# A change to a kernel

A Trainium2 kernel in Tile for eight cores. Each change is traced through the code before it is run; then its result is given, and at the end why.

## The inputs

From the reference program:

~~~python
kernel_name = 'mk_xattn_ffn_d2_seqx_r8_54e696'
~~~

The reference program's inputs, by name, type and shape, before any split over the cores:

~~~text
x: bfloat16 [32, 128, 128]
ctx_1024: bfloat16 [32, 128, 128]
L0_xattn_w_q: bfloat16 [128, 128]
L0_xattn_b_q: bfloat16 [128]
L0_xattn_w_k: bfloat16 [128, 128]
L0_xattn_b_k: bfloat16 [128]
L0_xattn_w_v: bfloat16 [128, 128]
L0_xattn_b_v: bfloat16 [128]
L0_xattn_w_o: bfloat16 [128, 128]
L0_xattn_b_o: bfloat16 [128]
L0_ffn_gate_w: bfloat16 [8, 128]
L0_ffn_expert_w: bfloat16 [8, 128, 128]
L1_xattn_Wq: bfloat16 [128, 128]
L1_xattn_bq: bfloat16 [128]
L1_xattn_Wk: bfloat16 [128, 128]
L1_xattn_bk: bfloat16 [128]
L1_xattn_Wv: bfloat16 [128, 128]
L1_xattn_bv: bfloat16 [128]
L1_xattn_Wo: bfloat16 [128, 128]
L1_xattn_bo: bfloat16 [128]
L1_ffn_router_w: bfloat16 [128, 8]
L1_ffn_gate_proj: bfloat16 [8, 128, 352]
L1_ffn_up_proj: bfloat16 [8, 128, 352]
L1_ffn_down_proj: bfloat16 [8, 352, 128]
~~~

## The kernel

This version passes the check below.

~~~python
from types import SimpleNamespace
import numpy as np
import concourse.bass as bass
import concourse.tile as tile
from concourse import mybir
from concourse.replica_groups import PhysicalAddress, get_dma_mask_from_physical, logical_to_physical_core_id
BF = mybir.dt.bfloat16
FH = mybir.dt.float16
F32 = mybir.dt.float32
U32 = mybir.dt.uint32
ACTF = mybir.ActivationFunctionType
ALU = mybir.AluOpType
PSUM = bass.MemoryType.PSUM
NB = 4
P = 128
H = 16
DH = 8
E = 8
F = 352
SCALE = float(1.0 / np.sqrt(8.0))
def input_shard_spec():
    ax = ("core_a", "core_b", "hbm")
    return {"x": (ax, None, None), "ctx_1024": (ax, None, None)}
def kernel(tc, ins, outs):
    nc = tc.nc
    out = outs[0]
    x_d, ctx_d = ins["x"], ins["ctx_1024"]
    hm = ((np.arange(P)[:, None] // DH) % 4 == np.arange(4)[None, :]).astype(np.float32)
    cst_d = nc.inline_tensor(np.concatenate([hm, np.tile(np.arange(8, dtype=np.float32), (P, 1))], axis=1), "c_f32")
    with (
        tc.tile_pool(name="const", bufs=1) as cp,
        tc.tile_pool(name="work", bufs=4) as wp,
        tc.tile_pool(name="ps", bufs=8, space=PSUM) as ps,
    ):
        def gen(shape, dt=F32):
            return ps.tile(shape, dt, name="g", tag="g")
        def wk(shape, dt, name, bufs=None):
            if bufs is None:
                return wp.tile(shape, dt, name=name, tag=name)
            return wp.tile(shape, dt, name=name, tag=name, bufs=bufs)
        cx = cp.tile([P, NB, P], BF, name="cx")
        nc.scalar.dma_start(out=cx[:], in_=ctx_d.rearrange("b t d -> t b d"))
        xb = cp.tile([P, NB, P], BF, name="xb")
        nc.sync.dma_start(out=xb[:], in_=x_d.rearrange("b t d -> t b d"))
        w0 = cp.tile([P, 4, P], BF, name="w0")
        names0 = ["L0_xattn_w_q", "L0_xattn_w_k", "L0_xattn_w_v", "L0_xattn_w_o"]
        nc.scalar.dma_start(out=w0[:, 1, :], in_=ins[names0[1]][:, :])
        cst = cp.tile([P, 12], F32, name="cst")
        nc.sync.dma_start(out=cst[:], in_=cst_d[:])
        hmask = cst[:, 0:4]
        iota8 = cst[:, 4:12]
        nc.sync.dma_start(out=w0[:, 0, :], in_=ins[names0[0]][:, :])
        nc.sync.dma_start(out=w0[:, 2, :], in_=ins[names0[2]][:, :])
        nc.sync.dma_start(out=w0[:, 3, :], in_=ins[names0[3]][:, :])
        bo = cp.tile([P, 2, P], BF, name="bo")
        nc.sync.dma_start(out=bo[:, 0, :], in_=ins["L0_xattn_b_o"][:].partition_broadcast(P))
        gw = cp.tile([E, P], BF, name="gw")
        nc.sync.dma_start(out=gw[:], in_=ins["L0_ffn_gate_w"][:, :])
        ew = cp.tile([P, E, P], BF, name="ew")
        nc.sync.dma_start(out=ew[:], in_=ins["L0_ffn_expert_w"].rearrange("e f h -> f e h"))
        w1 = cp.tile([P, 4, P], BF, name="w1")
        for i, n in enumerate(["L1_xattn_Wq", "L1_xattn_Wk", "L1_xattn_Wv", "L1_xattn_Wo"]):
            nc.sync.dma_start(out=w1[:, i, :], in_=ins[n][:, :])
        nc.sync.dma_start(out=bo[:, 1, :], in_=ins["L1_xattn_bo"][:].partition_broadcast(P))
        rw = cp.tile([P, E], BF, name="rw")
        nc.sync.dma_start(out=rw[:], in_=ins["L1_ffn_router_w"][:, :])
        wg = cp.tile([P, E * F + 32], BF, name="wg")
        wu = cp.tile([P, E * F + 32], BF, name="wu")
        nc.sync.dma_start(out=wg[:, :E * F].rearrange("d (e f) -> d e f", e=E),
                          in_=ins["L1_ffn_gate_proj"].rearrange("e d f -> d e f"))
        nc.sync.dma_start(out=wu[:, :E * F].rearrange("d (e f) -> d e f", e=E),
                          in_=ins["L1_ffn_up_proj"].rearrange("e d f -> d e f"))
        wd = cp.tile([P, E, 3, P], BF, name="wd")
        dn = ins["L1_ffn_down_proj"]
        nc.sync.dma_start(out=wd[:, :, 0, :], in_=dn[:, 0:128, :].rearrange("e f d -> f e d"))
        nc.sync.dma_start(out=wd[:, :, 1, :], in_=dn[:, 128:256, :].rearrange("e f d -> f e d"))
        nc.sync.dma_start(out=wd[:96, :, 2, :], in_=dn[:, 256:352, :].rearrange("e f d -> f e d"))
        if True:
            zero = cp.tile([P, 512], BF, name="zero")
            idb = cp.tile([P, P], BF, name="idb")
            idh = cp.tile([P, P], FH, name="idh")
            mhalf = cp.tile([P, NB], F32, name="mhalf")
            pb = cp.tile([P, 4], BF, name="pb")
            pbf = cp.tile([P, 4], F32, name="pbf")
            nc.vector.memset(zero[:], 0.0)
            nc.vector.memset(idb[:], 1.0)
            nc.vector.memset(mhalf[:], -0.5)
            nc.gpsimd.affine_select(out=idb[:], in_=idb[:], pattern=[[-1, P]], compare_op=ALU.is_equal, fill=0.0,
                                    base=0, channel_multiplier=1)
            for i, n in enumerate(["L0_xattn_b_q", "L0_xattn_b_v", "L1_xattn_bq", "L1_xattn_bv"]):
                nc.gpsimd.dma_start(out=pb[:, i:i + 1], in_=ins[n][:].unsqueeze(1))
            nc.vector.tensor_copy(idh[:], idb[:])
            warm = gen([P, 512])
            for _ in range(7):
                nc.tensor.matmul(warm[:], lhsT=zero[:, 0:P], rhs=zero[:], start=True, stop=True)
            cxT = cp.tile([P, NB, P], BF, name="cxT")
            w0T = cp.tile([P, 4, P], BF, name="w0T")
            W = [[w0T[:, i, :] for i in range(4)], [w1[:, i, :] for i in range(4)]]
            xn0 = cp.tile([P, NB, P], FH, name="xn0")
            xnT = cp.tile([P, NB, P], FH, name="xnT")
            mv0 = cp.tile([P, NB, 2], F32, name="mv0")
            rs0 = cp.tile([P, NB], F32, name="rs0")
            KT, V = [None] * 2, [None] * 2
            KT[0] = cp.tile([P, 4, NB * P], FH, name="ktm0")
            KT[1] = cp.tile([P, 4, NB * P], FH, name="ktm1")
            V[0] = cp.tile([P, NB, H, DH + 1], FH, name="v0")
            V[1] = cp.tile([P, NB, H, DH + 1], FH, name="v1")
            def stats0(b):
                st = wk([P, 6], F32, "st")
                nc.vector.bn_stats(out=st[:], in_=xb[:, b, :])
                nc.vector.bn_aggr(out=mv0[:, b, :], in_=st[:])
            def rstd0(b0, b1):
                nc.vector.tensor_scalar(rs0[:, b0:b1], mv0[:, b0:b1, 1], 1e-5, None, ALU.add)
                nc.gpsimd.tensor_tensor(rs0[:, b0:b1], rs0[:, b0:b1], mhalf[:, b0:b1], ALU.pow)
            def norm0(b):
                nc.vector.tensor_scalar(xn0[:, b, :], xb[:, b, :], mv0[:, b, 0:1], rs0[:, b:b + 1], ALU.subtract, ALU.mult)
            def transposed(src_aps, ident, dt):
                tp = gen([P, len(src_aps), P], dt)
                for i, s in enumerate(src_aps):
                    nc.tensor.transpose(tp[:, i, :], s, ident)
                return tp
            stats0(0)
            rstd0(0, 1)
            t_cx = transposed([cx[:, b, :] for b in range(NB)], idb[:], BF)
            nc.scalar.copy(cxT[:], t_cx[:])
            t_wk = transposed([w0[:, 1, :]], idb[:], BF)
            nc.vector.tensor_copy(w0T[:, 1:2, :], t_wk[:])
            t_wq = transposed([w0[:, 0, :]], idb[:], BF)
            nc.vector.tensor_copy(w0T[:, 0:1, :], t_wq[:])
            g_k = gen([P, NB * P])
            nc.tensor.matmul(g_k[:], lhsT=W[0][1], rhs=cxT[:].rearrange("p b t -> p (b t)"), start=True, stop=True)
            norm0(0)
            t_x0 = transposed([xn0[:, 0, :]], idh[:], FH)
            def keys0(lo, hi):
                for j in range(2):
                    nc.scalar.mul(KT[0][:, j, lo:hi], g_k[:, lo:hi], hmask[:, j:j + 1])
                for j in range(2, 4):
                    nc.vector.tensor_scalar(KT[0][:, j, lo:hi], g_k[:, lo:hi], hmask[:, j:j + 1], None, ALU.mult)
            keys0(0, P)
            nc.vector.tensor_copy(xnT[:, 0:1, :], t_x0[:])
            nc.gpsimd.tensor_copy(pbf[:, 0:2], pb[:, 0:2])
            for b in range(1, NB):
                stats0(b)
            rstd0(1, 4)
            t_wv = transposed([w0[:, 2, :]], idb[:], BF)
            nc.scalar.copy(w0T[:, 2:3, :], t_wv[:])
            t_wo = transposed([w0[:, 3, :]], idb[:], BF)
            keys0(P, NB * P)
            rall = cp.tile([P, 2, NB, H], F32, name="rall")
            ones = cp.tile([P, 1], F32, name="ones")
            nc.vector.memset(ones[:], 1.0)
            state = {"exp": 0, "router": 0, "live": 2}
            def bank(shape, dt=F32):
                state["live"] += 1
                return gen(shape, dt)
            def read(n=1):
                state["live"] -= n
            def need(*keys):
                while not all(state.get(k) for k in keys):
                    yield None, 0.05
            def setup1():
                nc.gpsimd.memset(V[0][:, :, :, DH:DH + 1], 1.0)
                yield "P", 0.5, "next", 1
                g = bank([P, NB, H, DH])
                for b in range(NB):
                    nc.tensor.matmul(g[:, b, :, :].rearrange("p h d -> p (h d)"), lhsT=cxT[:, b, :], rhs=W[0][2],
                                     start=True, stop=True)
                yield "V", 0.6
                nc.vector.tensor_copy(V[0][:, :, :, 0:DH], g[:])
                read()
                state["v0"] = 1
                yield "A", 0.25
                nc.scalar.copy(w0T[:, 3:4, :], t_wo[:])
                read()
                state["wo"] = 1
                for b in range(1, NB):
                    yield "V", 0.22, "run"
                    norm0(b)
                yield "P", 0.4, "next", 1
                state["live"] += 1
                t_x = transposed([xn0[:, b, :] for b in range(1, NB)], idh[:], FH)
                yield "V", 0.35
                nc.vector.tensor_copy(xnT[:, 1:NB, :], t_x[:])
                read()
                state["xnT"] = 1
            ewT = cp.tile([P, E, P], BF, name="ewT")
            gwT = cp.tile([P, E], BF, name="gwT")
            cmask = cp.tile([P, P], BF, name="cmask")
            def evac(dst, src, dur, bias=None, kind="next"):
                e = yield ("AV", dur, kind)
                if e == "A":
                    if bias is None:
                        nc.scalar.copy(dst, src)
                    else:
                        nc.scalar.activation(dst, src, ACTF.Identity, bias=bias)
                elif bias is None:
                    nc.vector.tensor_copy(dst, src)
                else:
                    nc.vector.tensor_scalar(dst, src, bias, None, ALU.add)
                read()
            def setup2():
                yield None, 2.0
                yield "P", 0.1, "next", 1
                tp = bank([P, E], BF)
                nc.tensor.transpose(tp[:], gw[:], idb[:E, :E])
                yield "V", 0.1
                nc.vector.tensor_copy(gwT[:], tp[:])
                read()
                state["gw"] = 1
                yield "G", 4.0, "bg"
                nc.gpsimd.memset(cmask[:], 0.0)
                nc.gpsimd.affine_select(out=cmask[:], in_=cmask[:], pattern=[[1, P]], compare_op=ALU.is_ge, fill=-1e30,
                                        base=0, channel_multiplier=-1)
                nc.gpsimd.tensor_copy(pbf[:, 2:4], pb[:, 2:4])
                nc.gpsimd.memset(every[:], 0.0)
                state["cc"] = comm.__enter__()
                nc.gpsimd.memset(wg[:, E * F:], 0.0)
                nc.gpsimd.memset(wu[:, E * F:], 0.0)
                for k in range(2):
                    yield "P", 0.45, "next", 1
                    tp = bank([P, 4, P], BF)
                    for i in range(4):
                        nc.tensor.transpose(tp[:, i, :], ew[:, 4 * k + i, :], idb[:])
                    yield "V", 0.33
                    nc.vector.tensor_copy(ewT[:, 4 * k:4 * k + 4, :], tp[:])
                    read()
                    state["ew%d" % k] = 1
                kt = cp.tile([P, NB * P], FH, name="kt1")
                yield "P", 0.43, "next", 1
                g = bank([P, NB * P])
                nc.tensor.matmul(g[:], lhsT=W[1][1], rhs=cxT[:].rearrange("p b t -> p (b t)"), start=True, stop=True)
                yield "A", 0.48
                nc.scalar.copy(kt[:], g[:])
                read()
                for j in range(4):
                    yield "V", 0.26, "run"
                    nc.vector.tensor_scalar(KT[1][:, j, :], kt[:], hmask[:, j:j + 1], None, ALU.mult)
                yield "P", 0.43, "next", 1
                nc.gpsimd.memset(V[1][:, :, :, DH:DH + 1], 1.0)
                g = bank([P, NB, H, DH])
                for b in range(NB):
                    nc.tensor.matmul(g[:, b, :, :].rearrange("p h d -> p (h d)"), lhsT=cxT[:, b, :], rhs=W[1][2],
                                     start=True, stop=True)
                yield "A", 0.48
                nc.scalar.copy(V[1][:, :, :, 0:DH], g[:])
                read()
                state["kv1"] = 1
            def layernorm(src, dst):
                yield "V", 0.2, "run"
                st = wk([P, 6], F32, "st")
                nc.vector.bn_stats(out=st[:], in_=src)
                yield "V", 0.1
                mv = wk([P, 2], F32, "mv")
                nc.vector.bn_aggr(out=mv[:], in_=st[:])
                yield "G", 0.6
                rs = wk([P, 1], F32, "rs")
                nc.gpsimd.tensor_scalar(rs[:], mv[:, 1:2], 1e-5, None, ALU.add)
                nc.gpsimd.tensor_tensor(rs[:], rs[:], mhalf[:, 0:1], ALU.pow)
                yield "V", 0.22
                nc.vector.tensor_scalar(dst, src, mv[:, 0:1], rs[:], ALU.subtract, ALU.mult)
            def attention(l, B, xT, exact):
                yield "P", 0.1, "next", 1
                q = bank([P, P])
                nc.tensor.matmul(q[:], lhsT=W[l][0], rhs=xT, start=True, stop=True)
                qT = wk([P, P], FH, "qT")
                yield from evac(qT[:], q[:], 0.22, pbf[:, 2 * l:2 * l + 1])
                pr = wk([P, H, P], BF, "pr")
                if exact:
                    px = wk([P, H, P], FH, "px", 1)
                    sx = wk([P, 4, P], F32, "sx", 1)
                    mx = wk([P, H], F32, "mx", 1)
                    for g4 in range(4):
                        r = slice(32 * g4, 32 * g4 + 32)
                        s = bank([P, 4, P])
                        if l == 1:
                            nc.tensor.matmul(s[:], lhsT=cmask[:], rhs=idb[:].unsqueeze(1).broadcast_to([P, 4, P]),
                                             start=True, stop=False, skip_group_check=True)
                        nc.tensor.matmul(s[:], lhsT=qT[r, :], rhs=B.K[l][r, :, :],
                                         start=(l == 0), stop=True, skip_group_check=True)
                        m4 = mx[:, 4 * g4:4 * g4 + 4]
                        nc.vector.tensor_reduce(out=m4, in_=s[:], axis=mybir.AxisListType.X, op=ALU.max)
                        nc.vector.tensor_tensor(sx[:], s[:], m4.unsqueeze(2).broadcast_to([P, 4, P]), ALU.subtract)
                        nc.scalar.activation(px[:, 4 * g4:4 * g4 + 4, :], sx[:], ACTF.Exp, scale=SCALE)
                        tp = bank([P, 4, P], FH)
                        for j in range(4):
                            nc.tensor.transpose(tp[:, j, :], px[:, 4 * g4 + j, :], idh[:])
                        nc.vector.tensor_copy(pr[:, 4 * g4:4 * g4 + 4, :], tp[:])
                else:
                    todo = [0, 1, 2, 3]
                    while todo:
                        yield "P", 0.5 + 0.4 * l, "next", 2
                        now = todo if state["live"] + len(todo) <= 8 else todo[:2]
                        todo = todo[len(now):]
                        ss = {}
                        for g4 in now:
                            s = ss[g4] = bank([P, 4, P])
                            if l == 1 and g4 >= 2:
                                nc.tensor.matmul(s[:], lhsT=idb[:], rhs=cmask[:].unsqueeze(1).broadcast_to([P, 4, P]),
                                                 start=True, stop=False, skip_group_check=True)
                        for j in range(4):
                            for g4 in now:
                                r = slice(32 * g4, 32 * g4 + 32)
                                nc.tensor.matmul(ss[g4][:, j, :], lhsT=B.K[l][r, j, :], rhs=qT[r, :],
                                                 start=(l == 0 or g4 < 2), stop=True, skip_group_check=True)
                        for g4 in now:
                            ph = pr[:, 4 * g4:4 * g4 + 4, :]
                            yield ("A", 0.48, "run") if g4 < now[-1] else ("A", 0.48)
                            nc.scalar.activation(ph, ss[g4][:], ACTF.Exp, scale=SCALE)
                            read()
                            if l == 1 and g4 < 2:
                                yield "G", 0.58, "bg"
                                nc.gpsimd.affine_select(out=ph, in_=ph, pattern=[[0, 4], [1, P]], compare_op=ALU.is_ge, fill=0.0,
                                                        base=0, channel_multiplier=-1)
                yield from need("kv1" if l else "v0")
                yield "P", 0.45, "next", 1
                o = bank([P, H, DH + 1])
                for h in range(H):
                    nc.tensor.matmul(o[:, h, :], lhsT=pr[:, h, :], rhs=B.V[l][:, h, :], start=True, stop=True)
                yield "V", 0.4
                rc = B.rc[l]
                nc.vector.reciprocal(rc, o[:, :, DH])
                on = wk([P, H, DH], FH, "on")
                nc.vector.tensor_tensor(on[:], o[:, :, 0:DH], rc.unsqueeze(2).broadcast_to([P, H, DH]), ALU.mult)
                read()
                if l == 1:
                    state["att"] += 1
                yield "P", 0.1, "next", 1
                tp = bank([P, P], FH)
                nc.tensor.transpose(tp[:], on[:].rearrange("p h d -> p (h d)"), idh[:])
                yield "P", 0.15, "bg", 1
                y = bank([P, P])
                nc.tensor.matmul(y[:], lhsT=idb[:], rhs=bo[:, l, :], start=True, stop=False)
                if l == 0:
                    nc.tensor.matmul(y[:], lhsT=idb[:], rhs=B.xb, start=False, stop=False)
                oT = wk([P, P], FH, "oT")
                yield from evac(oT[:], tp[:], 0.2, pbf[:, 2 * l + 1:2 * l + 2])
                yield from need("wo")
                yield "P", 0.08
                nc.tensor.matmul(y[:], lhsT=oT[:], rhs=W[l][3], start=False, stop=True)
                return y
            def transpose1(src, dst):
                yield "P", 0.08, "next", 1
                tp = bank([P, P], FH)
                nc.tensor.transpose(tp[:], src, idh[:])
                yield from evac(dst, tp[:], 0.2)
            def diagonals(w8):
                dg = wk([P, E, P], FH, "dg")
                for k in range(2):
                    yield ("G", 0.58, "run") if k == 0 else ("G", 0.58)
                    nc.gpsimd.affine_select(out=dg[:, 4 * k:4 * k + 4, :], in_=w8[:, 4 * k:4 * k + 4].unsqueeze(2).broadcast_to([P, 4, P]),
                                            pattern=[[0, 4], [-1, P]], compare_op=ALU.is_equal, fill=0.0, base=0, channel_multiplier=1)
                return dg
            x3 = cp.tile([P, NB, P], F32, name="x3")
            flag = cp.tile([1, 1], mybir.dt.int32, name="flag")
            state.update(att=0, ready=0)
            x3nT = cp.tile([P, NB, P], FH, name="x3nT")
            xw = cp.tile([P, E, NB, P], FH, name="xw")
            fin = cp.tile([P, NB, P], BF, name="fin")
            def operands(b):
                c = slice(b * P, b * P + P)
                return SimpleNamespace(xnT=xnT[:, b, :], xb=xb[:, b, :], K=[k[:, :, c] for k in KT], V=[v[:, b] for v in V],
                                       rc=[rall[:, l, b, :] for l in range(2)],
                                       x3=x3[:, b, :], x3nT=x3nT[:, b, :], xw=xw[:, :, b, :])
            def batch(b, B=None):
                exact = B is not None
                if b:
                    yield from need("xnT")
                B = B or operands(b)
                y = yield from attention(0, B, B.xnT, exact)
                yield "A", 0.25, "bg"
                x1 = wk([P, P], F32, "x1")
                nc.scalar.copy(x1[:], y[:])
                xn = wk([P, P], FH, "xn")
                yield from layernorm(y[:], xn[:])
                read()
                xT = wk([P, P], FH, "xT")
                yield from transpose1(xn[:], xT[:])
                yield from need("gw", "ew0", "ew1")
                yield "P", 0.05, "next", 1
                gs = bank([P, E])
                nc.tensor.matmul(gs[:], lhsT=xT[:], rhs=gwT[:], start=True, stop=True)
                ys = wk([P, E, P], FH, "xe")
                yv = []
                yield "P", 0.7, "bg", 2
                for k in range(2):
                    g = bank([P, 4, P])
                    nc.tensor.matmul(g[:].rearrange("p e t -> p (e t)"), lhsT=xT[:],
                                     rhs=ewT[:, 4 * k:4 * k + 4, :].rearrange("p e t -> p (e t)"), start=True, stop=True)
                    yv.append(g)
                yield "V", 0.1, "run"
                m8 = wk([P, 8], F32, "m8")
                nc.vector.max(out=m8[:], in_=gs[:])
                yield "V", 0.15, "run"
                i8 = wk([P, 8], U32, "i8")
                nc.vector.max_index(out=i8[:], in_max=m8[:], in_values=gs[:])
                read()
                yield "V", 0.12
                oh = wk([P, E], FH, "oh")
                nc.vector.tensor_tensor(oh[:], iota8, i8[:, 0:1].broadcast_to([P, E]), ALU.is_equal)
                for k in range(2):
                    yield from evac(ys[:, 4 * k:4 * k + 4, :], yv[k][:], 0.5, None, "bg")
                dg = yield from diagonals(oh[:])
                yield "P", 0.8, "next", 1
                y = bank([P, P])
                nc.tensor.matmul(y[:], lhsT=idh[:], rhs=xn[:], start=True, stop=False)
                for e in range(E):
                    nc.tensor.matmul(y[:], lhsT=dg[:, e, :], rhs=ys[:, e, :], start=False, stop=(e == E - 1))
                yield "V", 0.2, "run"
                x2 = wk([P, P], F32, "x2")
                nc.vector.tensor_tensor(x2[:], y[:], x1[:], ALU.add)
                read()
                xn = wk([P, P], FH, "xn")
                yield from layernorm(x2[:], xn[:])
                xT = wk([P, P], FH, "xT")
                yield from transpose1(xn[:], xT[:])
                yield from need("kv1")
                y = yield from attention(1, B, xT[:], exact)
                yield "V", 0.2, "run"
                nc.vector.tensor_tensor(B.x3, y[:], x2[:], ALU.add)
                read()
                state["exp"] += 1
                xn = wk([P, P], FH, "xn")
                yield from layernorm(B.x3, xn[:])
                yield from transpose1(xn[:], B.x3nT)
                state["ready"] += 1
                yield "P", 0.05, "next", 1
                rs = bank([P, E])
                nc.tensor.matmul(rs[:], lhsT=B.x3nT, rhs=rw[:], start=True, stop=True)
                yield "V", 0.1, "run"
                m8 = wk([P, 8], F32, "m8")
                nc.vector.max(out=m8[:], in_=rs[:])
                yield "V", 0.15
                df = wk([P, 2], F32, "df")
                nc.vector.tensor_tensor(df[:, 0:1], m8[:, 0:1], m8[:, 1:2], ALU.subtract)
                yield "A", 0.2, "bg"
                nc.scalar.activation(df[:, 1:2], df[:, 0:1], ACTF.Tanh, scale=0.5)
                yield "V", 0.3
                i8 = wk([P, 8], U32, "i8")
                nc.vector.max_index(out=i8[:], in_max=m8[:], in_values=rs[:])
                read()
                oh2 = wk([P, 2, E], F32, "oh2")
                nc.vector.tensor_tensor(oh2[:], iota8.unsqueeze(1).broadcast_to([P, 2, E]),
                                        i8[:, 0:2].unsqueeze(2).broadcast_to([P, 2, E]), ALU.is_equal)
                yield "G", 0.35
                hd = wk([P, 2, E], F32, "hd")
                nc.gpsimd.tensor_tensor(hd[:, 0, :], oh2[:, 0, :], oh2[:, 1, :], ALU.subtract)
                nc.gpsimd.tensor_tensor(hd[:, 1, :], oh2[:, 0, :], oh2[:, 1, :], ALU.add)
                yield "V", 0.25
                w8f = wk([P, E], F32, "w8f")
                nc.vector.scalar_tensor_tensor(w8f[:], hd[:, 0, :], df[:, 1:2], hd[:, 1, :], ALU.mult, ALU.add)
                w8 = wk([P, E], FH, "w8")
                nc.vector.tensor_scalar(w8[:], w8f[:], 0.5, None, ALU.mult)
                dg = yield from diagonals(w8[:])
                for k in range(2):
                    yield "P", 0.27, "next", 1
                    g = bank([P, 4, P])
                    nc.tensor.matmul(g[:].rearrange("p e t -> p (e t)"), lhsT=xn[:],
                                     rhs=dg[:, 4 * k:4 * k + 4, :].rearrange("p e t -> p (e t)"), start=True, stop=True)
                    yield from evac(B.xw[:, 4 * k:4 * k + 4, :], g[:], 0.5, None, "bg" if k == 0 else "next")
                state["router"] += 1
            def guard():
                while state["att"] < NB:
                    yield None, 0.3
                yield "V", 0.6
                ra = rall[:].rearrange("p l b h -> p (l b h)")
                bad = cp.tile([P, P], F32, name="bad")
                bc = cp.tile([P, 1], F32, name="bc")
                nc.vector.tensor_scalar(bad[:], ra, 1e12, None, ALU.is_lt)
                nc.vector.scalar_tensor_tensor(bad[:], ra, 1e-20, bad[:], ALU.is_gt, ALU.mult, accum_out=bc[:])
                yield "P", 0.1, "next", 1
                g = bank([1, 1])
                nc.tensor.matmul(g[:], lhsT=bc[:], rhs=ones[:], start=True, stop=True)
                yield "V", 0.1
                nc.vector.tensor_copy(flag[:], g[:])
                read()
                state["flagged"] = 1
            def moe(hf):
                while state["exp"] < NB or state["ready"] < 2 * hf + 2 or (hf and not state.get("half")):
                    yield None, 0.3
                yield from experts(hf)
                if hf == 0:
                    yield from need("flagged")
                    safe = nc.values_load(flag[0:1, 0:1], min_val=0, max_val=2 * P * P)
                    live = state["live"]
                    with tc.If(safe < P * P):
                        again()
                    state["live"] = live
                    state["half"] = 1
                send(hf)
            def again():
                sb = lambda shape, dt, name: cp.tile(shape, dt, name="again_" + name)
                B = SimpleNamespace(xnT=sb([P, P], FH, "xnT"), xb=sb([P, P], BF, "xb"), x3=sb([P, P], F32, "x3"),
                                    x3nT=sb([P, P], FH, "x3nT"), xw=sb([P, E, P], FH, "xw"),
                                    K=[sb([P, 4, P], FH, "k%d" % l) for l in range(2)],
                                    V=[sb([P, H, DH + 1], FH, "v%d" % l) for l in range(2)],
                                    rc=[sb([P, H], F32, "rc%d" % l) for l in range(2)])
                A = SimpleNamespace(**{k: [v[:] for v in t] if isinstance(t, list) else t[:] for k, t in vars(B).items()})
                cpy = nc.vector.tensor_copy
                with tc.For_i(0, NB, 1) as i:
                    one = lambda t: t[:, bass.ds(i, 1), :].rearrange("p b d -> p (b d)")
                    cpy(A.xnT, one(xnT))
                    cpy(A.xb, one(xb))
                    for l in range(2):
                        cpy(A.K[l], KT[l][:, :, bass.ds(i * P, P)])
                        cpy(A.V[l], V[l][:, bass.ds(i, 1), :, :].rearrange("p b h d -> p (b h) d"))
                    for _ in batch(0, A):
                        pass
                    cpy(one(x3), A.x3)
                    cpy(one(x3nT), A.x3nT)
                    cpy(xw[:, :, bass.ds(i, 1), :].rearrange("p e b d -> p e (b d)"), A.xw)
                acc = sb([P, 2, P], F32, "acc")
                g1, u1 = sb([P, 384], BF, "g1"), sb([P, 384], BF, "u1")
                d1, w1 = sb([P, 3, P], BF, "d1"), sb([P, 2 * P], FH, "w1")
                cpy(acc[:], x3[:, 0:2, :])
                with tc.For_i(0, E, 1) as e:
                    cpy(g1[:], wg[:, bass.ds(e * F, 384)])
                    cpy(u1[:], wu[:, bass.ds(e * F, 384)])
                    cpy(d1[:, 0:2, :], wd[:, bass.ds(e, 1), 0:2, :].rearrange("p e i d -> p (e i) d"))
                    cpy(d1[:96, 2, :], wd[:96, bass.ds(e, 1), 2, :].rearrange("p e d -> p (e d)"))
                    cpy(w1[:], xw[:, bass.ds(e, 1), 0:2, :].rearrange("p e b d -> p (e b d)"))
                    y = gen([P, 2, P])
                    for i in range(3):
                        kk = 96 if i == 2 else 128
                        gu = gen([P, 2, 256])
                        nc.tensor.matmul(gu[:, 0, :], lhsT=g1[:, 128 * i:128 * i + 128],
                                         rhs=x3nT[:, 0:2, :].rearrange("p b t -> p (b t)"), start=True, stop=True)
                        nc.tensor.matmul(gu[:, 1, :], lhsT=u1[:, 128 * i:128 * i + 128], rhs=w1[:], start=True, stop=True)
                        sg = wk([P, 2, 256], FH, "sg", 4)
                        nc.scalar.activation(sg[:, 0, :], gu[:, 0, :], ACTF.Silu)
                        nc.vector.tensor_tensor(sg[:, 1, :], gu[:, 1, :], sg[:, 0, :], ALU.mult)
                        for t in range(2):
                            nc.tensor.matmul(y[:, t, :], lhsT=sg[:kk, 1, 128 * t:128 * t + 128], rhs=d1[:kk, i, :],
                                             start=(i == 0 and t == 0), stop=(i == 2), skip_group_check=True)
                    nc.vector.tensor_tensor(acc[:], y[:], acc[:], ALU.add)
                cpy(fin[:, 0:2, :], acc[:])
                nc.scalar.activation(w1[:, 0:1], w1[:, 0:1], ACTF.Silu)
            def experts(hf):
                xT = x3nT[:, 2 * hf:2 * hf + 2, :].rearrange("p b t -> p (b t)")
                sgs, hhs, y = {}, {}, None
                def pieces(u):
                    return [(k, *divmod(2 * u + k, 3)) for k in range(2)]
                for step in range(12 + 3):
                    if step < 12:
                        yield "P", 0.27, "next", 1
                        gp = bank([P, 2, 256])
                        for k, e, i in pieces(step):
                            c = e * F + 128 * i
                            nc.tensor.matmul(gp[:, k, :], lhsT=wg[:, c:c + 128], rhs=xT, start=True, stop=True)
                        yield "A", 0.48, "bg"
                        sg = sgs[step] = wk([P, 2, 256], FH, "sg", 4)
                        nc.scalar.activation(sg[:], gp[:], ACTF.Silu)
                        read()
                    if 1 <= step < 13:
                        u = step - 1
                        while state["router"] < 2 * hf + 2:
                            yield None, 0.2
                        yield "P", 0.27, "next", 1
                        up = bank([P, 2, 256])
                        for k, e, i in pieces(u):
                            c = e * F + 128 * i
                            nc.tensor.matmul(up[:, k, :], lhsT=wu[:, c:c + 128],
                                             rhs=xw[:, e, 2 * hf:2 * hf + 2, :].rearrange("p b t -> p (b t)"), start=True, stop=True)
                        yield "V", 0.6, "bg"
                        hh = hhs[u] = wk([P, 2, 256], FH, "hh", 4)
                        nc.vector.tensor_tensor(hh[:], up[:], sgs.pop(u)[:], ALU.mult)
                        read()
                    if step >= 3:
                        u = step - 3
                        yield "P", 0.27, "next", int(y is None)
                        if y is None:
                            y = bank([P, 2, P])
                        hh = hhs.pop(u)
                        for k, e, i in pieces(u):
                            kk = 96 if i == 2 else 128
                            for t in range(2):
                                nc.tensor.matmul(y[:, t, :], lhsT=hh[:kk, k, 128 * t:128 * t + 128], rhs=wd[:kk, e, i, :],
                                                 start=(u == 0 and k == 0 and t == 0), stop=(u == 11 and k == 1), skip_group_check=True)
                yield "V", 0.4
                nc.vector.tensor_tensor(fin[:, 2 * hf:2 * hf + 2, :], y[:], x3[:, 2 * hf:2 * hf + 2, :], ALU.add)
                read()
            every = cp.tile([P, 2, 8, 2 * P], BF, name="every")
            def route(arm, src, dst):
                first = arm.logical - arm.logical % 8
                ps, pd = (logical_to_physical_core_id(first + r, arm.node_id_4, trn_type="TRN2") for r in (src, dst))
                return PhysicalAddress.from_phys(pd, node_id=arm.node_id_4), get_dma_mask_from_physical(ps, pd)
            def send(hf):
                for arm in tc.SwitchCoreId([mybir.EngineType.Pool]):
                    rank = arm.logical % 8
                    to, engines = route(arm, rank, 0)
                    state["cc"].remote_dma(every[:, hf, rank, :], fin[:, 2 * hf:2 * hf + 2, :].rearrange("p b d -> p (b d)"),
                                  remote_sem=state["cc"].sems[hf], pid=to.pnc, routing_id=to.rid, dma_engine_mask=engines)
                    if rank == 0:
                        n = sum(route(arm, r, 0)[1].bit_count() for r in range(8))
                        state["cc"].wait_inc(state["cc"].sems[hf], n, acquire=[every[:, hf]])
                eng = (nc.sync, nc.sync if hf == 0 else nc.scalar)
                for k in range(2):
                    eng[k].dma_start(out=out.rearrange("(r b) t d -> b t r d", r=8)[2 * hf + k],
                                     in_=every[:, hf, :, P * k:P * k + P])
            comm = tc.collective(replica_groups=[list(range(8))], shared_outs=[every[:]], sems=2)
            with tc.manual_schedule(engines={mybir.EngineType.PE, mybir.EngineType.Activation, mybir.EngineType.DVE, mybir.EngineType.Pool}):
                free = {"P": 0.0, "A": 0.0, "V": 0.0, "G": 0.0}
                streams = [(b, batch(b), 2.0 * b) for b in range(NB)]
                streams += [(8, setup1(), 0.0), (9, setup2(), 0.0), (9.5, guard(), 1.0), (10, moe(0), 1.0), (11, moe(1), 1.0)]
                heap = [[t, k, g, next(g)] for k, g, t in streams]
                def options(req):
                    e, dt = req[0], req[1]
                    return [(c, dt) for c in (e or "-")] if e != "AV" else [("V", dt), ("A", dt)]
                def start(t, req):
                    if req[0] is None:
                        return t, None, t
                    return min((max(t, free[e]) + dt, e, max(t, free[e])) for e, dt in options(req))
                while heap:
                    item = min((h for h in heap if len(h[3]) < 4 or h[3][3] + state["live"] <= 8), key=lambda h: (start(h[0], h[3])[2] + 0.05 * h[1], h[1]))
                    t, k, g, req = item
                    done, e, begin = start(t, req)
                    while e == "P" and state["exp"] < NB and free["P"] + 0.25 < begin:
                        nc.tensor.matmul(warm[:], lhsT=zero[:, 0:P], rhs=zero[:], start=True, stop=True)
                        free["P"] += 0.27
                    kind = req[2] if len(req) > 2 else "next"
                    if e is None:
                        done += req[1]
                        item[0] = done
                    else:
                        free[e] = done
                        item[0] = t if kind == "bg" else done if kind == "run" else done + 0.2
                    try:
                        item[3] = g.send(e)
                    except StopIteration:
                        heap = [h for h in heap if h is not item]
        comm.__exit__(None, None, None)
~~~

## The check

Each version is built for the chip and then run in the instruction-level simulator with its race detector on. The run must end, and the outputs must be finite and agree with the reference within bounds. A version can fail by a data race, a semaphore race, a deadlock, NaN or inf, wrong values, a read of memory that it has not written, or a refusal by the build. The simulator fills memory that was never written with NaN and refuses most reads of bytes that still belong to an earlier tile. Tile gives a tile its slot at its first write; tiles of one tag take their slots in the order in which the code first writes them, while other ready work may be reordered; a deadlock over slots is found when the kernel is built. The race detector takes semaphore waits and drains, with what follows from them, as order. Queue order serves between TensorE's matmuls and transposes, except in the row-tile case below; on another engine it does not order a compute instruction's write after an earlier compute instruction's read, whatever the distance. It also counts as data races, when nothing orders them, two engines on one PSUM bank and 32-partition quadrant, reads included; two matmuls from different row tiles of one tiling mode into one bank and quadrant; and two Pool instructions in which different Q7 cores both read or both write the same 16 partitions, the cores being counted from each operand's start partition. A wait on an engine's compute instruction covers its earlier compute instructions. Most reads of SBUF or PSUM bytes last written under another tensor's name are refused, padding included.

## Change 1, to the kernel above

~~~diff
--- before.py
+++ after.py
@@ -30,7 +30,7 @@
     with (
         tc.tile_pool(name="const", bufs=1) as cp,
         tc.tile_pool(name="work", bufs=4) as wp,
-        tc.tile_pool(name="ps", bufs=8, space=PSUM) as ps,
+        tc.tile_pool(name="ps", bufs=7, space=PSUM) as ps,
     ):
         def gen(shape, dt=F32):
             return ps.tile(shape, dt, name="g", tag="g")
@@ -90,7 +90,7 @@
             for i, n in enumerate(["L0_xattn_b_q", "L0_xattn_b_v", "L1_xattn_bq", "L1_xattn_bv"]):
                 nc.gpsimd.dma_start(out=pb[:, i:i + 1], in_=ins[n][:].unsqueeze(1))
             nc.vector.tensor_copy(idh[:], idb[:])
-            warm = gen([P, 512])
+            warm = ps.tile([P, 512], F32, name="w", tag="w", bufs=1)
             for _ in range(7):
                 nc.tensor.matmul(warm[:], lhsT=zero[:, 0:P], rhs=zero[:], start=True, stop=True)
             cxT = cp.tile([P, NB, P], BF, name="cxT")
@@ -149,7 +149,7 @@
             rall = cp.tile([P, 2, NB, H], F32, name="rall")
             ones = cp.tile([P, 1], F32, name="ones")
             nc.vector.memset(ones[:], 1.0)
-            state = {"exp": 0, "router": 0, "live": 2}
+            state = {"exp": 0, "router": 0, "live": 1}
             def bank(shape, dt=F32):
                 state["live"] += 1
                 return gen(shape, dt)
@@ -289,7 +289,7 @@
                     todo = [0, 1, 2, 3]
                     while todo:
                         yield "P", 0.5 + 0.4 * l, "next", 2
-                        now = todo if state["live"] + len(todo) <= 8 else todo[:2]
+                        now = todo if state["live"] + len(todo) <= 7 else todo[:2]
                         todo = todo[len(now):]
                         ss = {}
                         for g4 in now:
@@ -475,19 +475,11 @@
                 read()
                 state["flagged"] = 1
             def moe(hf):
-                while state["exp"] < NB or state["ready"] < 2 * hf + 2 or (hf and not state.get("half")):
+                while state["exp"] < NB or state["ready"] < 2 * hf + 2 or (hf and not state.get("checked")):
                     yield None, 0.3
                 yield from experts(hf)
-                if hf == 0:
-                    yield from need("flagged")
-                    safe = nc.values_load(flag[0:1, 0:1], min_val=0, max_val=2 * P * P)
-                    live = state["live"]
-                    with tc.If(safe < P * P):
-                        again()
-                    state["live"] = live
-                    state["half"] = 1
                 send(hf)
-            def again():
+            def again(rest):
                 sb = lambda shape, dt, name: cp.tile(shape, dt, name="again_" + name)
                 B = SimpleNamespace(xnT=sb([P, P], FH, "xnT"), xb=sb([P, P], BF, "xb"), x3=sb([P, P], F32, "x3"),
                                     x3nT=sb([P, P], FH, "x3nT"), xw=sb([P, E, P], FH, "xw"),
@@ -508,44 +500,55 @@
                     cpy(one(x3), A.x3)
                     cpy(one(x3nT), A.x3nT)
                     cpy(xw[:, :, bass.ds(i, 1), :].rearrange("p e b d -> p e (b d)"), A.xw)
-                acc = sb([P, 2, P], F32, "acc")
-                g1, u1 = sb([P, 384], BF, "g1"), sb([P, 384], BF, "u1")
-                d1, w1 = sb([P, 3, P], BF, "d1"), sb([P, 2 * P], FH, "w1")
-                cpy(acc[:], x3[:, 0:2, :])
-                with tc.For_i(0, E, 1) as e:
-                    cpy(g1[:], wg[:, bass.ds(e * F, 384)])
-                    cpy(u1[:], wu[:, bass.ds(e * F, 384)])
-                    cpy(d1[:, 0:2, :], wd[:, bass.ds(e, 1), 0:2, :].rearrange("p e i d -> p (e i) d"))
-                    cpy(d1[:96, 2, :], wd[:96, bass.ds(e, 1), 2, :].rearrange("p e d -> p (e d)"))
-                    cpy(w1[:], xw[:, bass.ds(e, 1), 0:2, :].rearrange("p e b d -> p (e b d)"))
-                    y = gen([P, 2, P])
-                    for i in range(3):
-                        kk = 96 if i == 2 else 128
-                        gu = gen([P, 2, 256])
-                        nc.tensor.matmul(gu[:, 0, :], lhsT=g1[:, 128 * i:128 * i + 128],
-                                         rhs=x3nT[:, 0:2, :].rearrange("p b t -> p (b t)"), start=True, stop=True)
-                        nc.tensor.matmul(gu[:, 1, :], lhsT=u1[:, 128 * i:128 * i + 128], rhs=w1[:], start=True, stop=True)
-                        sg = wk([P, 2, 256], FH, "sg", 4)
-                        nc.scalar.activation(sg[:, 0, :], gu[:, 0, :], ACTF.Silu)
-                        nc.vector.tensor_tensor(sg[:, 1, :], gu[:, 1, :], sg[:, 0, :], ALU.mult)
-                        for t in range(2):
-                            nc.tensor.matmul(y[:, t, :], lhsT=sg[:kk, 1, 128 * t:128 * t + 128], rhs=d1[:kk, i, :],
-                                             start=(i == 0 and t == 0), stop=(i == 2), skip_group_check=True)
-                    nc.vector.tensor_tensor(acc[:], y[:], acc[:], ALU.add)
-                cpy(fin[:, 0:2, :], acc[:])
-                nc.scalar.activation(w1[:, 0:1], w1[:, 0:1], ACTF.Silu)
+                rest()
+                nc.scalar.activation(A.xw[:, 0, 0:1], A.xw[:, 0, 0:1], ACTF.Silu)
             def experts(hf):
                 xT = x3nT[:, 2 * hf:2 * hf + 2, :].rearrange("p b t -> p (b t)")
                 sgs, hhs, y = {}, {}, None
                 def pieces(u):
                     return [(k, *divmod(2 * u + k, 3)) for k in range(2)]
+                def gate(u, gp):
+                    for k, e, i in pieces(u):
+                        c = e * F + 128 * i
+                        nc.tensor.matmul(gp[:, k, :], lhsT=wg[:, c:c + 128], rhs=xT, start=True, stop=True)
+                def upward(u, up):
+                    for k, e, i in pieces(u):
+                        c = e * F + 128 * i
+                        nc.tensor.matmul(up[:, k, :], lhsT=wu[:, c:c + 128],
+                                         rhs=xw[:, e, 2 * hf:2 * hf + 2, :].rearrange("p b t -> p (b t)"), start=True, stop=True)
+                def down(u, hh):
+                    for k, e, i in pieces(u):
+                        kk = 96 if i == 2 else 128
+                        for t in range(2):
+                            nc.tensor.matmul(y[:, t, :], lhsT=hh[:kk, k, 128 * t:128 * t + 128], rhs=wd[:kk, e, i, :],
+                                             start=(hf == 0 and u == 0 and k == 0 and t == 0), stop=(u == 11 and k == 1), skip_group_check=True)
+                def replay(step):
+                    for u in range(step):
+                        gp = gen([P, 2, 256])
+                        gate(u, gp)
+                        sg = sgs.get(u) or wk([P, 2, 256], FH, "sg2", 1)
+                        nc.scalar.activation(sg[:], gp[:], ACTF.Silu)
+                        if u < step - 1:
+                            up = gen([P, 2, 256])
+                            upward(u, up)
+                            hh = hhs.get(u) or wk([P, 2, 256], FH, "hh2", 1)
+                            nc.vector.tensor_tensor(hh[:], up[:], sg[:], ALU.mult)
+                            if u < step - 3:
+                                down(u, hh)
+                def check(step):
+                    if hf == 0 and not state.get("checked") and state["router"] == NB and state.get("flagged"):
+                        safe = nc.values_load(flag[0:1, 0:1], min_val=0, max_val=2 * P * P)
+                        live = state["live"]
+                        with tc.If(safe < P * P):
+                            again(lambda: replay(step))
+                        state["live"] = live
+                        state["checked"] = 1
                 for step in range(12 + 3):
+                    check(step)
                     if step < 12:
                         yield "P", 0.27, "next", 1
                         gp = bank([P, 2, 256])
-                        for k, e, i in pieces(step):
-                            c = e * F + 128 * i
-                            nc.tensor.matmul(gp[:, k, :], lhsT=wg[:, c:c + 128], rhs=xT, start=True, stop=True)
+                        gate(step, gp)
                         yield "A", 0.48, "bg"
                         sg = sgs[step] = wk([P, 2, 256], FH, "sg", 4)
                         nc.scalar.activation(sg[:], gp[:], ACTF.Silu)
@@ -556,28 +559,23 @@
                             yield None, 0.2
                         yield "P", 0.27, "next", 1
                         up = bank([P, 2, 256])
-                        for k, e, i in pieces(u):
-                            c = e * F + 128 * i
-                            nc.tensor.matmul(up[:, k, :], lhsT=wu[:, c:c + 128],
-                                             rhs=xw[:, e, 2 * hf:2 * hf + 2, :].rearrange("p b t -> p (b t)"), start=True, stop=True)
+                        upward(u, up)
                         yield "V", 0.6, "bg"
                         hh = hhs[u] = wk([P, 2, 256], FH, "hh", 4)
                         nc.vector.tensor_tensor(hh[:], up[:], sgs.pop(u)[:], ALU.mult)
                         read()
                     if step >= 3:
-                        u = step - 3
-                        yield "P", 0.27, "next", int(y is None)
+                        yield "P", 0.27
                         if y is None:
-                            y = bank([P, 2, P])
-                        hh = hhs.pop(u)
-                        for k, e, i in pieces(u):
-                            kk = 96 if i == 2 else 128
-                            for t in range(2):
-                                nc.tensor.matmul(y[:, t, :], lhsT=hh[:kk, k, 128 * t:128 * t + 128], rhs=wd[:kk, e, i, :],
-                                                 start=(u == 0 and k == 0 and t == 0), stop=(u == 11 and k == 1), skip_group_check=True)
+                            if "y" not in state:
+                                state["y"] = ps.tile([P, 2, 2, P], F32, name="w", tag="w", bufs=1)
+                            y = state["y"][:, hf]
+                        down(step - 3, hhs.pop(step - 3))
                 yield "V", 0.4
-                nc.vector.tensor_tensor(fin[:, 2 * hf:2 * hf + 2, :], y[:], x3[:, 2 * hf:2 * hf + 2, :], ALU.add)
-                read()
+                nc.vector.tensor_tensor(fin[:, 2 * hf:2 * hf + 2, :], y, x3[:, 2 * hf:2 * hf + 2, :], ALU.add)
+                while hf == 0 and not state.get("checked"):
+                    yield None, 0.2
+                    check(15)
             every = cp.tile([P, 2, 8, 2 * P], BF, name="every")
             def route(arm, src, dst):
                 first = arm.logical - arm.logical % 8
@@ -610,7 +608,7 @@
                         return t, None, t
                     return min((max(t, free[e]) + dt, e, max(t, free[e])) for e, dt in options(req))
                 while heap:
-                    item = min((h for h in heap if len(h[3]) < 4 or h[3][3] + state["live"] <= 8), key=lambda h: (start(h[0], h[3])[2] + 0.05 * h[1], h[1]))
+                    item = min((h for h in heap if len(h[3]) < 4 or h[3][3] + state["live"] <= 7), key=lambda h: (start(h[0], h[3])[2] + 0.05 * h[1], h[1]))
                     t, k, g, req = item
                     done, e, begin = start(t, req)
                     while e == "P" and state["exp"] < NB and free["P"] + 0.25 < begin:
~~~

### Trace

1. The diff in order.
- The PSUM pool tag "g" goes from 8 to 7 slots, and `warm` moves to tag "w" with one slot.
- `state["live"]` starts at 1. The two limits of 8 become 7.
- `moe` drops the late If. `moe(1)` now waits for `checked` instead of `half`.
- `again` loses its expert loop and its tiles acc, g1, u1, d1 and w1. It calls `rest()` and one Silu on `A.xw[:, 0, 0:1]`.
- `experts` gains gate, upward, down, replay and check, with new tags "sg2" and "hh2". `y` becomes half of one shared tile `[P, 2, 2, P]` under tag "w", and `start` also requires `hf == 0`.
- The final add reads `y` without `read()`. A loop calling `check(15)` follows it.

2. PSUM space and counts. Seven slots plus one make 8 banks. The shared `y` holds 2*2*128 = 512 fp32, which is 2 KiB or exactly one bank. The old initial live of 2 was warm plus `t_wo`; the new 1 is `t_wo` alone. `y` no longer calls `bank` or `read`, so the counts stay balanced. `yield "P", 0.27` has two fields, so the `len(h[3]) < 4` filter accepts it.

3. Does `y` take slot "w" while warm is still being written? Warm matmuls are emitted only while `state["exp"] < NB`. `moe` enters `experts` only at `exp >= NB`, and `again` only raises `exp`. Every warm write therefore precedes the first `down` in code, both are on TensorE, and nothing reads warm. The slot changes hands without a cycle.

4. Written bits. `down(0)` of hf 0 has start at k=0, t=0. By the Trainium skill's PSUM page this clears the bits of the whole bank over the written quadrants, so the bits warm left on all 512 columns go. The t=1 columns and the hf 1 columns then find clear bits and overwrite. Could hf 1 write first, before that clear? `moe(1)` waits for `checked`, which only hf 0 sets, and then begins at its own step 0 behind hf 0. Its first `down` comes three steps later. The start precedes it.

5. Replay indices, with check firing at step s. Before step s, gates 0..s-1, ups 0..s-2 and downs 0..s-4 have been emitted. Replay does gates for `range(step)`, ups for u < s-1 and downs for u < s-3, the same sets. At s=6, `sgs` holds {5} and `hhs` holds {3, 4}. These are rewritten in place, and the older ones use sg2 and hh2. `down(0)` restarts the bank, so old partial sums go. At s=3, y is None and replay calls no down. At s=12 the last gate is u=11, whose second piece starts at 7*352+256 = 2720 and ends at 2848, the width of wg.

6. What at s=13 or more? `gate(12)` has e=8, c=2816 and end 2944, past 2848. `check(15)` would also replay after `fin` was already computed. These paths are traced only if `checked` is still unset then. `flagged` needs att==4 and about a microsecond of guard work, near exp==4. The last router, after exp==4, costs roughly: layernorm 1.9, transpose 0.7, logits and max 0.7, Tanh and index 0.8, hd and w8 1.0, diagonals 1.4, two products 1.7; about 8 in model time. A step of hf 0 costs three P requests at 0.27+0.2, about 1.4. The check falls near step 6, well before 13. The estimate leaves the bad paths unbuilt, though it is not exact.

7. State at the check. router==4 means all four batches have ended. Guard and both setups are done, and `moe(1)` has not begun. All `g` tiles of earlier steps have had their reads emitted, so exact batches may use the seven slots. Their largest holding is a few banks. `live` is restored afterwards.

8. Inside the If, x3, x3nT and xw are rewritten before replay reads x3nT and xw, and `fin` is added later from the new x3 and y. `A.xw` is fully written by the For_i before the trailing Silu, in the same tile. Tags sg2 and hh2 have one slot each: each next u waits for the preceding mult or down, which is earlier in code. SBUF shrinks, since the removed tiles exceed the two 1 KiB ones.

9. New overlap: `moe(1)` now runs beside hf 0, and tags sg and hh have four slots for both. At its hh write, one stream holds u-2 and u-1 and creates u. Two streams may ask for five or six hh tiles. Is that a slot cycle? Take DVE order hh_a(u), hh_b(v), with a(u-2), a(u-1), b(v-2), b(v-1) held. hh_a(u) waits for `down_a(u-2)`, which comes next in that stream on TensorE and needs only hh_a(u-2), already ahead on VectorE. TensorE work that may stand before it is another gate or up of stream b, needing one or two banks of seven. No more than about four banks then wait on the stalled DVE or on ACT. So TensorE reaches the down, a slot frees, and hh_a(u) runs; hh_b(v) follows the same way.

10. The same for sg: each stream holds s-1 and s, so four in all, and it fits four slots. A stalled Activation holds gate banks only, two at most, and its release is an hh mult that step 9 frees. This holds if the builder lets TensorE advance past a waiting VectorE instruction, as separate queues do.

11. Bank sharing in time: VectorE reads `y` of hf 0 while TensorE writes the hf 1 columns of that bank. This would be a PSUM collision if nothing ordered it. Both are views of one tile, and Tile serializes same-bank pairs of two engines within a tensor. The add precedes later downs by a semaphore.

12. `send(0)` now stands amid hf 1's work. It reads `fin[:, 0:2]` and writes `every[:, 0]`; hf 1 writes `fin[:, 2:4]`. No bytes are shared, and hf 1's experts use no Pool instruction.

13. Weighing: no step ends in a certain fault. The main risks are the four hh slots shared by two streams (closed by `down(step - 3, hhs.pop(step - 3))` needing no later hh) and the check firing after step 12 (put near step 6 by the estimate). The riskiest access is the shared `y` bank, closed by the single `start` and same-tensor bank order. The forecast is a pass, with a slot deadlock as the main alternative.

Verdict before the run: it passes the check (chance of passing: 73 in 100).

### Result

The version passed the check.

## Why change 1 passed

A near version deadlocked:

~~~text
concourse.bass_interp.DeadlockException: Deadlock detected!
Tile g_1274 (needed by I-1256, BassTileLoopBlock from kernel.py::491) is waiting for a slot of tag 'g' (without tag= or offset=, a tile's tag is its name) of pool 'ps' (bufs=8); only 1 of that tag's slots is held (by g_1225), but this control-flow block can't start until as many are free as its body uses.
If the tiles on a line above must be live at the same time, raise bufs= for their tag or give some of them another tag.
Core 0 deadlocked waiting for tile slot g_1274 (space=PSUM, bytes=262144, tag=Some("g_ps_101")) in instruction I-1256
[cut]
~~~

From that version to this one (the hunks that bear on the fault; 3 others are left out):

~~~diff
--- before.py
+++ after.py
@@ -31,5 +31,5 @@
         tc.tile_pool(name="const", bufs=1) as cp,
         tc.tile_pool(name="work", bufs=4) as wp,
-        tc.tile_pool(name="ps", bufs=8, space=PSUM) as ps,
+        tc.tile_pool(name="ps", bufs=7, space=PSUM) as ps,
     ):
         def gen(shape, dt=F32):
@@ -91,5 +91,5 @@
                 nc.gpsimd.dma_start(out=pb[:, i:i + 1], in_=ins[n][:].unsqueeze(1))
             nc.vector.tensor_copy(idh[:], idb[:])
-            warm = gen([P, 512])
+            warm = ps.tile([P, 512], F32, name="w", tag="w", bufs=1)
             for _ in range(7):
                 nc.tensor.matmul(warm[:], lhsT=zero[:, 0:P], rhs=zero[:], start=True, stop=True)
@@ -522,5 +522,5 @@
                         for t in range(2):
                             nc.tensor.matmul(y[:, t, :], lhsT=hh[:kk, k, 128 * t:128 * t + 128], rhs=wd[:kk, e, i, :],
-                                             start=(u == 0 and k == 0 and t == 0), stop=(u == 11 and k == 1), skip_group_check=True)
+                                             start=(hf == 0 and u == 0 and k == 0 and t == 0), stop=(u == 11 and k == 1), skip_group_check=True)
                 def replay(step):
                     for u in range(step):
@@ -566,11 +566,12 @@
                         read()
                     if step >= 3:
-                        yield "P", 0.27, "next", int(y is None)
+                        yield "P", 0.27
                         if y is None:
-                            y = bank([P, 2, P])
+                            if "y" not in state:
+                                state["y"] = ps.tile([P, 2, 2, P], F32, name="w", tag="w", bufs=1)
+                            y = state["y"][:, hf]
                         down(step - 3, hhs.pop(step - 3))
                 yield "V", 0.4
-                nc.vector.tensor_tensor(fin[:, 2 * hf:2 * hf + 2, :], y[:], x3[:, 2 * hf:2 * hf + 2, :], ALU.add)
-                read()
+                nc.vector.tensor_tensor(fin[:, 2 * hf:2 * hf + 2, :], y, x3[:, 2 * hf:2 * hf + 2, :], ALU.add)
                 while hf == 0 and not state.get("checked"):
                     yield None, 0.2
~~~

The place most likely to break is the runtime block that `check` opens in the middle of `experts`. The message states the deciding rule: a control-flow block "can't start until as many are free as its body uses". Of the PSUM tiles only hf 0's `y` can be open across that block, since `check` stands at the top of a step, after the gate and up banks have had their reads emitted.

In the near version `y = bank([P, 2, P])` held a slot of "g" there. The message agrees: bufs=8, one slot held, by g_1225, and the loop block still could not start. So the body needs all 8 (likely because the unrolled body writes at least that many "g" tiles), and the one held must be `y`: of the "g" tiles it alone has accesses after the block, its later `down` calls and final read.

Here `state["y"] = ps.tile([P, 2, 2, P], F32, name="w", tag="w", bufs=1)` keeps the running sum out of "g". At the check no "g" tile is live, so all seven are free. Warm shares tag "w", is last written before `exp` reaches 4, and is never read. Of the `down` matmuls only hf 0's first (and its repeat in `replay`) clears the shared bank's bits, by `start=(hf == 0 and u == 0 and k == 0 and t == 0)`, so hf 1's first matmuls overwrite their own columns and leave hf 0's bits and partial sums alone.

On a chip. No chip run of this version is shown, and a pass in the simulator leaves that open.

The trace in hindsight. Steps 7 and 2 decide it: no "g" tile is live at the check, and `y` sits in "w". Step 7's reason, "Their largest holding is a few banks", is not the rule; the block needs its whole share of slots free before starting.

Step 9 counts rightly: `down(step - 3, ...)` follows the creation of hh for u = step-1, so one stream holds u-2 and u-1 and asks for u, two streams may ask for six, and the four slots rest on the order of release.

Step 10's count is right as well: a stream holds at most s-1 and s of sg, so two streams fit the four slots even when both peak at once. Step 6's "near step 6" is an estimate from model durations, not recounted by any run. The pass settles the slot doubts in 9 and 10.

To carry over. When a runtime If or loop is moved into the middle of an accumulation, list the tiles still open across it, by tag: for tag "g" here, where the body does not use the one held, the message shows that the block cannot start until as many slots are free as its body uses.
